# A change to a kernel

A Trainium2 kernel in raw Bass. Each change is traced through the code before it is run; then its result is given, and at the end why.

## The kernel

This version passes the check below. Parts that the changes do not touch are left out, as marked.

~~~python
import concourse.bass as bass
from concourse import mybir
from contextlib import ExitStack
def conv_attn_hybrid_kernel(nc, x, norm_w, norm_b, wq, bq, wk, bk, wv, bv_rows, wo, bo,
                            l1_wqT, l1_bq, l1_wkvT, l1_bkv_rows, router_w, router_b_rows,
                            expert_w, expert_b9, c_ident, c_center, c_mean, c_group, c_sel, c_lower,
                            c_edges, out):
    fp32, bf16, fp16, i32 = mybir.dt.float32, mybir.dt.bfloat16, mybir.dt.float16, mybir.dt.int32
    ALU = mybir.AluOpType
    ACT = mybir.ActivationFunctionType
    AX = mybir.AxisListType
    B, C, N = x.shape
    P = 128
    T = 512
    NCH = N // T
    NALL = B * NCH
    KT = N // P
    KG = 1024
    NG = N // KG
    SLOTS = (T // P) * NG
    HQ = 256
# ... lines 22 to 29 left out
    E = router_w.shape[1]
# ... lines 31 to 46 left out
    with ctx:
# ... lines 48 to 66 left out
        rw_s = sb("rw_s", [P, E])
# ... lines 68 to 97 left out
        tt = sb("tt", [P, 2, T])
# ... lines 99 to 108 left out
        t1 = sb("t1", [P, 2, T])
        lg, ex, em, gt = (sb(n, [P, 4, E]) for n in ("lg", "ex", "em", "gt"))
# ... lines 111 to 114 left out
        gT = sb("gT", [P, T], bf16)
        zg = sb("zg", [P, 2, T])
        osb = zg[:, 1, :]
        ob = sb("ob", [P, T])
        waste = sb("waste", [P, T], bf16)
        above, equal = (y[:, i * 4 * E * E:(i + 1) * 4 * E * E].rearrange("p (a n) -> p a n", a=4) for i in range(2))
        psS = pb("psS", [P, 2, KG])
        psO = pb("psO", [P, T])
        ps0 = pb("ps0", [P, T])
        ps1 = pb("ps1", [P, T])
        ps2 = pb("ps2", [P, T])
# ... lines 126 to 135 left out
        scores_ready, max_taken, max_joined, parts_scaled, probs_made = (
# ... lines 137 to 140 left out
        pv_done, heads_copied, layer0_out = (sem(n) for n in ("pv_done", "heads_copied", "layer0_out"))
        tokens_turned, summed, mean_made, squared, rsqrt_step = (
# ... lines 143 to 146 left out
        l1_q_made, l1_q_stored, l1_kv_made, l1_kv_stored, edges_masked, block_summed, window_added = (
            sem(n) for n in ("l1_q_made", "l1_q_stored", "l1_kv_made", "l1_kv_stored", "edges_masked",
                             "block_summed", "window_added"))
        window_scaled, attended, t1_ready, logits_made, gate_step, exps_made = (
            sem(n) for n in ("window_scaled", "attended", "t1_ready", "logits_made", "gate_step", "exps_made"))
        compared, tie_step, tied, weighed, part_step, parted = (
            sem(n) for n in ("compared", "tie_step", "tied", "weighed", "part_step", "parted"))
        gates_turned, gates_stored, gate_spread, gated, expert_done, result_ready, stored = (
            sem(n) for n in ("gates_turned", "gates_stored", "gate_spread", "gated", "expert_done",
# ... lines 156 to 160 left out
        late += [(dst[:, :], src) for dst, src in (
            (lower, c_lower), (wq1_s, l1_wqT), (wkv1_s, l1_wkvT), (bkv1_s, l1_bkv_rows), (rw_s, router_w),
# ... lines 163 to 166 left out
        def first_slot(n):
            return LEAD + SLOTS * n
        def side_slot(n):
            return first_slot(n) + SIDE_START - SLOTS
        SCORE_AT = {first_slot(n) + i: (n, i) for n in range(NALL) for i in range(SLOTS)}
        KEY_AT = {first_slot(NCH * b) - KEY_LEAD + g: (b, g) for b in range(B) for g in range(NG)}
        QUERY_AT = {max(0, first_slot(n) - QUERY_LEAD): n for n in range(NALL)}
        QUERY_LOW_AT = {slot + 1: n for slot, n in QUERY_AT.items()}
        VALUE_AT = {first_slot(NCH * b) + VALUE_SLOT + 2 * g: (b, g) for b in range(B) for g in range(NG)}
        PV_AT = {first_slot(n) + PV_START + UNIT * u + s: (n, u, s)
                 for n in range(NALL) for u in range(2) for s in range(UNIT)}
        SIDE_AT = {side_slot(n) + j: (n, j) for n in range(1, NALL + 4) for j in range(SLOTS)}
# ... lines 179 to 185 stand in the diff
        NORM_AT = {first_slot(NCH * b - 1) + NORM_SLOT + t: (b, t) for b in range(1, B) for t in range(NCH)}
        TOTAL_AT = {slot: (SLOTS * n + i) // NG for slot, (n, i) in SCORE_AT.items() if i % NG == NG - 1}
        RING = [("group", 0)]
        for slot in range(END):
            if slot in SCORE_AT:
                RING.append(("scores", SLOTS * SCORE_AT[slot][0] + SCORE_AT[slot][1]))
# ... lines 192 to 197 left out
        TURN = {job: r for r, job in enumerate(RING)}
        def bank(kind, i):
# ... lines 200 to 207 stand in the diff
                if b:
                    sp.wait_ge(q_made, NCH * (b - 1) + t + 1)
                    sp.wait_ge(v_made, NG * (b - 1) + t // 2 + 1)
                tile = slice(t * T, (t + 1) * T)
                sp.dma_start(h[:, tile], x[bass.ds(b, 1), :, tile].rearrange("a c n -> (a c) n")).then_inc(x_loaded[t], 16)
            def load_residual(n):
                if n >= 2:
                    sp.wait_ge(t1_ready, n - 1)
                c = n % NCH
                sp.dma_start(tt[:, n % 2, :], x[bass.ds(n // NCH, 1), :, c * T:(c + 1) * T].rearrange("a c n -> (a c) n")
                             ).then_inc(residual_loaded, 16)
            def store(m):
                sp.wait_ge(result_ready, m + 1)
                c = m % NCH
                sp.dma_start(out[bass.ds(m // NCH, 1), :, c * T:(c + 1) * T].rearrange("a c n -> (a c) n"),
                             ob[:, :]).then_inc(stored, 16)
            def turn(n, i):
                u, g = i // UNIT, i % NG
                k = SLOTS * n + i
# ... lines 227 to 234 left out
            for dst, src in early:
                sp.dma_start(dst, src).then_inc(consts_loaded, 16)
            sp.wait_ge(setup_step, SETUP_STEPS)
            for slot in range(END):
                if slot - DELAY in SCORE_AT:
                    turn(*SCORE_AT[slot - DELAY])
# ... lines 241 to 249 stand in the diff
        def rsqrt_seed(eng, s, step, base, k):
            eng.tensor_scalar(s[1].bitcast(i32), s[0].bitcast(i32), 1, None, ALU.logical_shift_right).then_inc(step, 1)
            eng.wait_ge(step, base + k + 1)
            eng.tensor_scalar(s[3].bitcast(i32), s[1].bitcast(i32), -1.0, RSQRT_SEED, ALU.mult, ALU.add).then_inc(step, 1)
            eng.tensor_scalar(s[0], s[0], -0.5, None, ALU.mult).then_inc(step, 1)
            return k + 3
        def rsqrt_newton(eng, s, step, base, k, halves):
            for _ in range(3):
                eng.wait_ge(step, base + k)
                eng.tensor_tensor(s[1], s[3], s[3], ALU.mult).then_inc(step, 1)
                eng.wait_ge(step, base + k + 1)
                eng.tensor_tensor(s[2], s[1], s[0], ALU.mult).then_inc(step, 1)
                eng.wait_ge(step, base + k + 2)
                eng.tensor_tensor(s[1], s[2], halves, ALU.add).then_inc(step, 1)
                eng.wait_ge(step, base + k + 3)
                eng.tensor_tensor(s[3], s[3], s[1], ALU.mult).then_inc(step, 1)
# ... lines 266 to 268 left out
        def _(pool):
# ... lines 270 to 273 left out
            def residual(m):
                pool.wait_ge(heads_copied, m + 1)
                pool.wait_ge(residual_loaded, 16 * (m + 1))
                nc.gpsimd.tensor_tensor(tt[:, m % 2, :], osb, tt[:, m % 2, :], ALU.add).then_inc(layer0_out, 1)
            def join_sums(t):
                p = t % 2
                pool.wait_ge(parts_scaled, t + 1)
                pool.wait_ge(probs_made, NG * t + NG)
                nc.gpsimd.tensor_tensor(prod[:, p, :], rowsum[:, p, :], rescale[:, p, :], ALU.mult).then_inc(total_made, 1)
                pool.wait_ge(total_made, 3 * t + 1)
                nc.gpsimd.tensor_tensor(prod[:, p, 0:2], prod[:, p, 0:2], prod[:, p, 2:4], ALU.add).then_inc(total_made, 1)
                pool.wait_ge(total_made, 3 * t + 2)
                nc.gpsimd.tensor_tensor(total[:, p:p + 1], prod[:, p, 0:1], prod[:, p, 1:2], ALU.add).then_inc(total_made, 1)
            def part_weights(t):
                p = t % 2
                pool.wait_ge(inverse_made, t + 1)
                nc.gpsimd.tensor_scalar(weight[:, p, :], rescale[:, p, :], inverse[:, p:p + 1], PTOP, ALU.mult,
                                        ALU.mult).then_inc(weights_made, 1)
            def ln_mean(k, m):
                pool.wait_ge(summed[k], m + 1)
                nc.gpsimd.tensor_scalar(nmean[k][:, :], tsum[k][:, :], -1.0 / C, None, ALU.mult).then_inc(mean_made[k], 1)
            def ln_rsqrt(k, m):
                s = [rsm[k][:, i, :] for i in range(4)]
                assert rsqrt_newton(nc.gpsimd, s, rsqrt_step[k], RSQRT_STEPS * m, 4, halves[:, :]) == RSQRT_STEPS
                if k == 0:
                    pool.wait_ge(rsqrt_step[0], RSQRT_STEPS * (m + 1))
                    nc.gpsimd.tensor_tensor(noff[:, :], nmean[0][:, :], s[3], ALU.mult).then_inc(offset_made, 1)
            def mask_edges(m):
                pool.wait_ge(l1_kv_stored, 2 * m + 2)
                for s in (0, 1):
                    last = nc.gpsimd.tensor_tensor(v3[:, :, 2 * s, :], v3[:, :, 1, :],
                                                   edges[:, s, :].unsqueeze(2).to_broadcast([P, 4, P]), ALU.mult)
                last.then_inc(edges_masked, 1)
            def break_ties(m):
                pool.wait_ge(compared, m + 1)
                nc.gpsimd.tensor_tensor(equal[:, :, :], equal[:, :, :],
                                        lower[:, :].unsqueeze(1).to_broadcast([P, 4, E * E]), ALU.mult).then_inc(tie_step, 1)
                pool.wait_ge(tie_step, m + 1)
                nc.gpsimd.tensor_tensor(above[:, :, :], above[:, :, :], equal[:, :, :], ALU.add).then_inc(tied, 1)
            def gate_parts(m):
# ... lines 314 to 316 left out
                part = [gparts[:, :, :].rearrange("p a (r n) -> p a r n", n=GROW)[:, :, :, q * E:(q + 1) * E]
                        for q in range(GPARTS)]
                nc.gpsimd.tensor_tensor(gt4[:, :, GPARTS, :], gt4[:, :, 0, :],
                                        rsm[1][:, 3, :].unsqueeze(2).to_broadcast([P, 4, E]), ALU.mult).then_inc(part_step, 1)
# ... lines 321 to 323 left out
                nc.gpsimd.tensor_tensor(gr[:, :, :, :], gt4[:, :, :, :], part[0], ALU.subtract).then_inc(part_step, 1)
                pool.wait_ge(part_step, 4 * m + 3)
# ... lines 326 to 350 stand in the diff
                if slot - 1 in TOTAL_AT:
                    part_weights(TOTAL_AT[slot - 1])
# ... lines 353 to 359 stand in the diff
                act.dma_start(dst, src).then_inc(consts_loaded, 16)
            act.wait_ge(consts_loaded, CONSTS)
            act.wait_ge(consts_made, 4)
            nc.scalar.activation(sel[GROWS:GROWS + E * GPARTS, :, :].rearrange("p a n -> p (a n)"), self32, ACT.Copy).then_inc(consts_made, 1)
            nc.scalar.activation(identb[:, :], ident[:, :], ACT.Copy).then_inc(consts_made, 1)
# ... lines 365 to 370 left out
            def normalise(b, t):
                if t == 0:
                    act.wait_ge(prep_step, PREP_STEPS * b + PREP_STEPS)
                tile = h[:, t * T:(t + 1) * T]
                nc.scalar.activation(tile, tile, ACT.Identity, bias=gsm[:, 6:7], scale=gsm[:, 5:6]).then_inc(h_ready, 1)
            def key_high(b, g):
                i = NG * b + g
                act.wait_ge(k_made, i + 1)
                nc.scalar.activation(kh[:, g * KG:(g + 1) * KG], bank("keys", i), ACT.Identity, bias=bk_c).then_inc(k_high, 1)
            def query_high(n):
                act.wait_ge(q_made, n + 1)
                nc.scalar.activation(qh[:, n % 2, :], ps1[:, :], ACT.Identity, bias=bq_c).then_inc(q_high, 1)
            def value_high(b, g):
                i = NG * b + g
                act.wait_ge(v_made, i + 1)
                nc.scalar.activation(vh[:, 8 * g:8 * g + 8, :], bank("values", i).rearrange("p (a n) -> p a n", a=8),
                                     ACT.Copy).then_inc(v_high, 1)
            def part_scales(n, i):
                t = (SLOTS * n + i) // NG
                act.wait_ge(max_joined, t + 1)
                nc.scalar.activation(rescale[:, t % 2, :], nb[:, t % 2, :], ACT.Exp, scale=-1.0,
                                     bias=nbm[:, t % 2:t % 2 + 1]).then_inc(parts_scaled, 1)
            def exponentiate(n, i):
# ... lines 394 to 398 left out
                nc.scalar.activation(probs[:, k % RP, :], bank("scores", k), ACT.Exp, scale=sc[:, :],
                                     bias=nb[:, t % 2, g:g + 1],
# ... lines 401 to 410 left out
            def copy_heads(n):
                act.wait_ge(pv_done, 2 * UNIT * (n + 1))
                if n >= 4:
                    act.wait_ge(expert_done, E * (n - 3))
                nc.scalar.activation(osb, psO[:, :], ACT.Identity, scale=vsc[:, :], bias=bo_c).then_inc(heads_copied, 1)
            def ln_sums(k, m):
                act.wait_ge(tokens_turned[k], m + 1)
                if m and k == 0:
                    act.wait_ge(scaled, m)
                if m and k == 1:
                    act.wait_ge(squared[1], m)
                for u in range(4):
                    part = slice(u * P, (u + 1) * P)
                    last = nc.scalar.activation(xt[k][:, part], ps0[:, part], ACT.Copy, accum_out=tsum[k][:, u:u + 1])
                last.then_inc(summed[k], 1)
            def ln_squares(k, m, dst):
                act.wait_ge(mean_made[k], m + 1)
                if k == 1 and m:
                    act.wait_ge(squared[1], m)
                    act.wait_ge(rsqrt_step[1], RSQRT_STEPS * (m - 1) + 1)
                for u in range(4):
                    part = slice(u * P, (u + 1) * P)
                    last = nc.scalar.activation(dst[:, part], xt[k][:, part], ACT.Square, bias=nmean[k][:, u:u + 1],
                                                accum_out=tsq[k][:, u:u + 1])
                last.then_inc(squared[k], 1)
            def ln_scale(m):
                act.wait_ge(offset_made, m + 1)
                for u in range(4):
                    part = slice(u * P, (u + 1) * P)
                    last = nc.scalar.activation(y[:, part], xt[0][:, part], ACT.Identity, scale=rsm[0][:, 3, u:u + 1],
                                                bias=noff[:, u:u + 1])
                last.then_inc(scaled, 1)
            def ln_store(m):
                act.wait_ge(norm_turned, m + 1)
                nc.scalar.activation(y[:, :], ps0[:, :], ACT.Copy).then_inc(normed, 1)
# ... lines 446 to 453 stand in the diff
                else:
                    for part in (0, 1):
                        last = nc.scalar.activation(mcur[:, part, :], mst[:, ring_slot(m, 1 + part), :], ACT.Copy,
                                                    scale=float(C) ** -0.5)
                last.then_inc(window_scaled, 1)
            def exp_logits(m):
                act.wait_ge(gate_step, GATE_STEPS * m + 4)
                nc.scalar.activation(ex[:, :, :], em[:, :, :], ACT.Exp).then_inc(exps_made, 1)
            def store_centred(i):
                act.wait_ge(centred, i + 1)
                dst = ew_s[:, 4 * i:4 * i + 4, :].rearrange("p a n -> p (a n)") if i < 2 else rw_s[:, :]
# ... lines 465 to 495 stand in the diff
                if slot - DELAY in SCORE_AT:
                    split_high(*SCORE_AT[slot - DELAY])
# ... lines 498 to 509 left out
                    store_centred(CENTRE_AT[slot])
                if slot in HEADS_AT:
                    copy_heads(HEADS_AT[slot])
# ... lines 513 to 519 stand in the diff
            def setup():
                k = 0
                def link(ins):
                    nonlocal k
                    ins.then_inc(setup_step, 1)
                    k += 1
                    dve.wait_ge(setup_step, k)
                dve.wait_ge(wv_turned, 1)
                link(v.tensor_copy(wv_t, ps0[:, 0:P]))
                link(v.tensor_copy(bv_c, ps1[:, 0:1]))
                dve.wait_ge(wvo_made, 1)
                link(v.tensor_copy(wvo_s[:, :], ps0[:, P:2 * P]))
                link(v.tensor_tensor(bo_c, bo_c, ps1[:, 1:2], ALU.add))
                dve.wait_ge(abs_made, 1)
                link(v.scalar_tensor_tensor(most, cabs[:, 0:1], XHAT_MAX, cabs[:, 1:2], ALU.mult, ALU.add))
# ... lines 535 to 562 left out
                def link(ins):
                    ins.then_inc(prep_step, 1)
                    link.k += 1
                    dve.wait_ge(prep_step, PREP_STEPS * b + link.k)
# ... lines 567 to 630 left out
            def ln_seed(k, m):
                dve.wait_ge(squared[k], m + 1)
                if k == 1 and m:
                    dve.wait_ge(parted, m)
                s = [rsm[k][:, i, :] for i in range(4)]
                v.tensor_scalar(s[0], tsq[k][:, :], 1.0 / C, LN_EPS, ALU.mult, ALU.add).then_inc(rsqrt_step[k], 1)
                dve.wait_ge(rsqrt_step[k], RSQRT_STEPS * m + 1)
                rsqrt_seed(v, s, rsqrt_step[k], RSQRT_STEPS * m, 1)
            def l1_keys_values(m, i):
                dve.wait_ge(l1_kv_made, 2 * m + i + 1)
                kv = ps0[:, :].rearrange("p (a n) -> p a n", a=2)
                v.tensor_tensor(k3[:, 2 * i:2 * i + 2, :], kv[:, :, 0:P],
                                bkv1_s[:, 0:P].unsqueeze(1).to_broadcast([P, 2, P]), ALU.add)
                v.tensor_tensor(v3[:, 2 * i:2 * i + 2, 1, :], kv[:, :, P:2 * P],
                                bkv1_s[:, P:2 * P].unsqueeze(1).to_broadcast([P, 2, P]), ALU.add).then_inc(l1_kv_stored, 1)
            def add_windows(m, i):
# ... lines 647 to 649 left out
                if m or i:
                    dve.wait_ge(window_added, 2 * m + i)
                if m % NCH == 0 and i == 0:
                    for part in (1, 2):
                        last = v.tensor_copy(mst[:, ring_slot(m, i + part), :], ps0[:, part * P:(part + 1) * P])
                    last.then_inc(window_added, 1)
                    return
                first = ring_slot(m, i)
                if first + 1 < WR:
                    have = mst[:, first:first + 2, :].rearrange("p a n -> p (a n)")
                    v.tensor_tensor(have, ps0[:, 0:2 * P], have, ALU.add)
                else:
                    for part in (0, 1):
                        have = mst[:, ring_slot(m, i + part), :]
                        v.tensor_tensor(have, ps0[:, part * P:(part + 1) * P], have, ALU.add)
# ... lines 665 to 671 stand in the diff
                    link.k += 1
                    dve.wait_ge(gate_step, GATE_STEPS * m + link.k)
                link.k = k0
                return link
            def gate_logits(m):
# ... lines 677 to 683 stand in the diff
                link(v.tensor_reduce(lm[:, :].unsqueeze(2), lg[:, :, :], AX.X, ALU.max))
                v.tensor_tensor(em[:, :, :], lg[:, :, :], lm[:, :].unsqueeze(2).to_broadcast([P, 4, E]),
                                ALU.subtract).then_inc(gate_step, 1)
            def gate_compare(m):
                dve.wait_ge(l1_q_made, min(m + 3, NALL))
                grid = [P, 4, E, E]
                other, own = lg[:, :, :].unsqueeze(2).to_broadcast(grid), lg[:, :, :].unsqueeze(3).to_broadcast(grid)
                v.tensor_tensor(above[:, :, :].rearrange("p a (e n) -> p a e n", e=E), other, own, ALU.is_gt)
                v.tensor_tensor(equal[:, :, :].rearrange("p a (e n) -> p a e n", e=E), other, own,
                                ALU.is_equal).then_inc(compared, 1)
            def gate_weights(m):
                dve.wait_ge(tied, m + 1)
                link = gate_chain(m, 4)
                link(v.tensor_reduce(rank[:, :, :].rearrange("p a n -> p (a n)").unsqueeze(2),
                                     above[:, :, :].rearrange("p a (e n) -> p (a e) n", e=E), AX.X, ALU.add))
                dve.wait_ge(exps_made, m + 1)
                link(v.scalar_tensor_tensor(gt[:, :, :], rank[:, :, :], 1.5, ex[:, :, :], ALU.is_lt, ALU.mult))
                link(v.tensor_reduce(es[:, :].unsqueeze(2), gt[:, :, :], AX.X, ALU.add))
                link(v.reciprocal(er[:, :], es[:, :]))
                thrice = [P, 4, GPARTS, E]
                v.tensor_tensor(gt4[:, :, 0:GPARTS, :], gt[:, :, :].unsqueeze(2).to_broadcast(thrice),
                                er[:, :].unsqueeze(2).unsqueeze(3).to_broadcast(thrice), ALU.mult).then_inc(weighed, 1)
                assert link.k == GATE_STEPS, link.k
            def gate_input(m, e):
                dve.wait_ge(gate_spread, E * m + e + 1)
                if e == 1:
# ... lines 710 to 745 stand in the diff
            dve.wait_ge(consts_loaded, CONSTS)
            dve.wait_ge(consts_made, 6)
# ... lines 748 to 750 left out
            for slot in range(END):
# ... lines 752 to 765 left out
                if slot in GROUP_AT:
                    copy_group_statistics(GROUP_AT[slot])
# ... lines 768 to 774 stand in the diff
        def _(pe):
            mm = nc.tensor.matmul
            pe.wait_ge(consts_loaded, CONSTS)
            pe.wait_ge(consts_made, 6)
            mm(ps1[:, 0:1], bv_s, ident[:, 0:1], start=True, stop=True)
            nc.tensor.transpose(ps0[:, 0:P], wv_s, ident[:, :]).then_inc(wv_turned, 1)
            pe.wait_ge(setup_step, 2)
            mm(ps1[:, 1:2], wo_s, bv_c, start=True, stop=True)
            mm(ps0[:, P:2 * P], wv_t, wo_s, start=True, stop=True).then_inc(wvo_made, 1)
            pe.wait_ge(abs_made, 4)
            pe.wait_ge(setup_step, 5)
            for i in range(3):
                last = mm(ps0[:, i:i + 1], wabs[:, i, :], most, start=True, stop=True)
            last.then_inc(bounds_made, 1)
            pe.wait_ge(setup_step, 7)
            mm(ps0[0:3, 0:P], bound, ident[:, :], start=True, stop=True).then_inc(bounds_turned, 1)
            pe.wait_ge(setup_step, 9)
            mm(ps0[:, 0:3], ones[0:3, :], amd, start=True, stop=True).then_inc(bounds_shared, 1)
            pe.wait_ge(setup_step, SETUP_STEPS)
            def bank_free(kind, i):
# ... lines 795 to 798 left out
                if before == "scores":
                    pe.wait_ge(probs_made, k + 1)
# ... lines 801 to 806 left out
            def group_statistics(b):
                bank_free("group", b)
                pe.wait_ge(prep_step, PREP_STEPS * b + NCH + 2)
                mm(bank("group", b)[:, 0:2], group[:, :], chst[:, :], start=True, stop=True).then_inc(group_summed, 1)
            def project_keys(b, g):
# ... lines 812 to 814 left out
                for u in range(2):
                    last = mm(bank("keys", i)[:, u * T:(u + 1) * T], wk_s[:, :], h[:, g * KG + u * T:g * KG + (u + 1) * T],
# ... lines 817 to 824 left out
            def project_values(b, g):
                i = NG * b + g
                bank_free("values", i)
                for u in range(8):
                    at = g * KG + u * P
                    last = mm(bank("values", i)[:, u * P:(u + 1) * P], h[:, at:at + P], wvo_s[:, :], start=True, stop=True)
                last.then_inc(v_made, 1)
            def scores(n, i):
# ... lines 833 to 839 left out
                dst = bank("scores", k)
                query = slice(i // NG * P, (i // NG + 1) * P)
                for q, key, first, final in ((qh, kh, True, False), (qh, kl, False, False), (ql, kh, False, True)):
                    for half in range(KG // T):
                        at = g * KG + half * T
                        last = mm(dst[:, half * T:(half + 1) * T], q[:, n % 2, query], key[:, at:at + T],
                                  start=first, stop=final)
                last.then_inc(scores_ready, 1)
            def values(n, u, s):
# ... lines 849 to 857 left out
                dst = psO[:, u * HQ:(u + 1) * HQ]
                for w in range(4):
# ... lines 860 to 863 left out
                    last = mm(dst, vl[:, kt, :], high, start=False, stop=(kt == KT - 1))
                last.then_inc(pv_done, 1)
            def turn_tokens(k, m, src, ready):
                pe.wait_ge(ready, m + 1)
                if k == 0 and m >= 2:
                    pe.wait_ge(summed[1], m - 1)
                for u in range(4):
                    last = nc.tensor.transpose(ps0[:, u * P:(u + 1) * P], src[:, u * P:(u + 1) * P], ident[:, :])
                last.then_inc(tokens_turned[k], 1)
            def turn_norm(m):
                pe.wait_ge(scaled, m + 1)
                for u in range(4):
                    last = nc.tensor.transpose(ps0[:, u * P:(u + 1) * P], y[:, u * P:(u + 1) * P], ident[:, :])
                last.then_inc(norm_turned, 1)
            def l1_queries(m):
                pe.wait_ge(l1_kv_stored, 2 * m + 2)
                mm(ps0[:, :], wq1_s[:, :], y[:, :], start=True, stop=True).then_inc(l1_q_made, 1)
            def l1_keys_values(m, i):
                pe.wait_ge(normed, m + 1)
                if i:
                    pe.wait_ge(l1_kv_stored, 2 * m + 1)
                for u in range(2):
                    last = mm(ps0[:, 2 * u * P:2 * (u + 1) * P], y[:, (2 * i + u) * P:(2 * i + u + 1) * P],
                              wkv1_s[:, :], start=True, stop=True)
                last.then_inc(l1_kv_made, 1)
            def l1_block(m, i):
                pe.wait_ge(edges_masked, m + 1)
                pe.wait_ge(l1_q_stored, m + 1)
                if i:
                    pe.wait_ge(window_added, 2 * m + 1)
                for u in range(2):
                    last = mm(ps0[:, 0:3 * P], k3[:, 2 * i + u, :],
                              v3[:, 2 * i + u, :, :].rearrange("p a n -> p (a n)"), start=(u == 0), stop=(u == 1))
# ... lines 897 to 902 stand in the diff
                              start=True, stop=True)
                last.then_inc(attended, 1)
# ... lines 905 to 914 stand in the diff
                    pe.wait_ge(centred_stored, i)
                src = ew_s[:, 4 * i:4 * i + 4, :].rearrange("p a n -> p (a n)") if i < 2 else rw_s[:, :]
# ... lines 917 to 966 stand in the diff
                    scores(*SCORE_AT[slot])
                if slot in KEY_AT:
# ... lines 969 to 975 left out
                if slot in CENTRE_AT:
                    centre(CENTRE_AT[slot])
# ... lines 978 to 984 stand in the diff
    from concourse.bass_utils import run_bass_kernel_spmd
    def arr(name):
        return np.ascontiguousarray(inputs[name])
# ... lines 988 to 1033 left out
~~~

## The check

Each version is built for the chip and then run in the instruction-level simulator with its race detector on. The run must end, and the outputs must be finite and agree with the reference within bounds. A version can fail by a data race, a semaphore race, a deadlock, NaN or inf, wrong values, a read of memory that it has not written, or a refusal by the build. The simulator fills memory that was never written with NaN and refuses most reads of bytes that still belong to an earlier tile.

## Change 1, to the kernel above

~~~diff
--- before.py
+++ after.py
@@ -179,7 +179,28 @@
         CENTRE_AT = {first_slot(0) + 8 + 2 * i: i for i in range(3)}
         HEADS_AT = {first_slot(n) + PV_START + 2 * UNIT - 1: n for n in range(NALL)}
         RESIDUAL_AT = {first_slot(n) + SIDE_START - 2: n for n in range(NALL)}
-        END = side_slot(NALL + 3) + 11
+        STEPS = {"residual": (1, 0), "turn0": (1, 1), "squares0": (1, 2), "norm0": (1, 3), "scale0": (1, 5), "back0": (1, 6),
+                 "pair0": (1, 7), "pair1": (1, 8), "queries": (1, 9), "block0": (1, 10), "block1": (1, 11),
+                 "sums": (2, 12), "attend": (2, 13), "turn1": (2, 15), "sums1": (3, 0), "squares1": (3, 3), "norm1": (3, 5),
+                 "router": (3, 9), "logits": (3, 10), "compare": (3, 11), "weights": (3, 12), "parts": (3, 13),
+                 "gates": (3, 15), "store_gates": (3, 15), "bias": (4, 0), "result": (4, 9), "store": (4, 10)}
+        STEPS.update({f"spread{e}": (4, e) for e in range(E)})
+        STEPS.update({f"expert{e}": (4, e + 1) for e in range(E)})
+        LAST = NALL - 1
+        CLOSER = {LAST - 1: {"router": (3, 6), "logits": (3, 7), "compare": (3, 8), "weights": (3, 9), "parts": (3, 9),
+                             "gates": (3, 10), "store_gates": (3, 10)},
+                  LAST: {"sums": (2, 0), "attend": (2, 1), "turn1": (2, 2), "sums1": (2, 4), "squares1": (2, 6),
+                         "norm1": (2, 11), "router": (2, 11), "logits": (2, 12), "compare": (2, 13), "weights": (2, 14),
+                         "parts": (2, 14), "gates": (2, 15), "store_gates": (3, 8), "bias": (3, 10), "result": (4, 2),
+                         "store": (4, 3)}}
+        CLOSER[LAST].update({f"spread{e}": (3 + (9 + e) // SLOTS, (9 + e) % SLOTS) for e in range(E)})
+        CLOSER[LAST].update({f"expert{e}": (3 + (10 + e) // SLOTS, (10 + e) % SLOTS) for e in range(E)})
+        DUE = {}
+        for m in range(NALL):
+            for step in STEPS:
+                lag, j = CLOSER.get(m, {}).get(step, STEPS[step])
+                DUE.setdefault((m + lag, j), {})[step] = m
+        END = side_slot(NALL + 3) + 4
         LOAD_AT = {first_slot(NCH * (b - 1) + t) + (-4 if t else 8): (b, t) for b in range(1, B) for t in range(NCH)}
         STAT_AT = {first_slot(NCH * (b - 1) + t) + (STAT_SLOT if t else 12): (b, t) for b in range(1, B) for t in range(NCH)}
         GROUP_AT = {first_slot(NCH * b - 1) + GROUP_SLOT: b for b in range(1, B)}
@@ -200,8 +221,10 @@
             return psS[:, TURN[kind, i] % 2, :]
         def ring_slot(m, i):
             return ((NB + 2) * (m // NCH) + 2 * (m % NCH) + i) % WR
-        def has(n, lag):
-            return lag <= n < NALL + lag
+        def t1_of(m):
+            return t1[:, m % 2, :] if m < LAST else h[:, 0:T]
+        def gate_bank(m):
+            return ps2 if m < LAST - 1 else psS[:, 0, 0:T]
         @block.sync
         def _(sp):
             def load_x(b, t):
@@ -241,9 +264,9 @@
                 if slot in LOAD_AT:
                     load_x(*LOAD_AT[slot])
                 if slot in SIDE_AT:
-                    n, j = SIDE_AT[slot]
-                    if j == 10 and has(n, 4):
-                        store(n - 4)
+                    due = DUE.get(SIDE_AT[slot], {})
+                    if "store" in due:
+                        store(due["store"])
                 if slot in RESIDUAL_AT:
                     load_residual(RESIDUAL_AT[slot])
             sp.wait_ge(stored, 16 * NALL)
@@ -326,25 +349,23 @@
                 nc.gpsimd.tensor_copy(part[1], gr[:, :, :, :]).then_inc(part_step, 1)
                 pool.wait_ge(part_step, 4 * m + 4)
                 nc.gpsimd.tensor_tensor(part[2], gr[:, :, :, :], part[1], ALU.subtract).then_inc(parted, 1)
-            def side(n, j):
-                if has(n, 1):
-                    if j == 0:
-                        residual(n - 1)
-                    if j == 1:
-                        ln_mean(0, n - 1)
-                    if j == 3:
-                        ln_rsqrt(0, n - 1)
-                    if j == 9:
-                        mask_edges(n - 1)
-                if has(n, 3):
-                    if j == 0:
-                        ln_mean(1, n - 3)
-                    if j == 5:
-                        ln_rsqrt(1, n - 3)
-                    if j == 11:
-                        break_ties(n - 3)
-                    if j == 13:
-                        gate_parts(n - 3)
+            def side(due):
+                if "residual" in due:
+                    residual(due["residual"])
+                if "turn0" in due:
+                    ln_mean(0, due["turn0"])
+                if "norm0" in due:
+                    ln_rsqrt(0, due["norm0"])
+                if "queries" in due:
+                    mask_edges(due["queries"])
+                if "sums1" in due:
+                    ln_mean(1, due["sums1"])
+                if "norm1" in due:
+                    ln_rsqrt(1, due["norm1"])
+                if "compare" in due:
+                    break_ties(due["compare"])
+                if "parts" in due:
+                    gate_parts(due["parts"])
             pool.wait_ge(consts_loaded, CONSTS)
             pool.wait_ge(consts_made, 6)
             for slot in range(END):
@@ -353,7 +374,7 @@
                 if slot in TOTAL_AT:
                     join_sums(TOTAL_AT[slot])
                 if slot in SIDE_AT:
-                    side(*SIDE_AT[slot])
+                    side(DUE.get(SIDE_AT[slot], {}))
         @block.scalar
         def _(act):
             for dst, src in late:
@@ -446,8 +467,10 @@
             def l1_query(m):
                 act.wait_ge(l1_q_made, m + 1)
                 nc.scalar.activation(q1[:, m % 2, :], ps0[:, :], ACT.Identity, bias=bq1_c).then_inc(l1_q_stored, 1)
-            def scale_window(m, tiles_added):
-                act.wait_ge(window_added, 2 * tiles_added)
+            def scale_window(m):
+                act.wait_ge(window_added, 2 * min(m + 2, NALL))
+                if m == LAST:
+                    act.wait_ge(attended, m)
                 first = ring_slot(m, 1)
                 if first + 1 < WR:
                     last = nc.scalar.activation(mcur[:, :, :], mst[:, first:first + 2, :], ACT.Copy, scale=float(C) ** -0.5)
@@ -465,31 +488,30 @@
                 nc.scalar.activation(dst, ps2[:, 0:dst.shape[1]], ACT.Copy).then_inc(centred_stored, 1)
             def store_gates(m):
                 act.wait_ge(gates_turned, m + 1)
-                nc.scalar.activation(gT[:, :], ps2[:, 0:T // 2].bitcast(bf16), ACT.Copy).then_inc(gates_stored, 1)
-            def side(n, j):
-                if has(n, 1):
-                    if j == 1:
-                        ln_sums(0, n - 1)
-                    if j == 2:
-                        ln_squares(0, n - 1, y)
-                    if j == 5:
-                        ln_scale(n - 1)
-                    if j == 6:
-                        ln_store(n - 1)
-                    if j == 9:
-                        l1_query(n - 1)
-                if has(n, 2):
-                    if j == 12:
-                        scale_window(n - 2, min(n, NALL))
-                if has(n, 3):
-                    if j == 0:
-                        ln_sums(1, n - 3)
-                    if j == 3:
-                        ln_squares(1, n - 3, waste)
-                    if j == 10:
-                        exp_logits(n - 3)
-                    if j == 15:
-                        store_gates(n - 3)
+                if m >= LAST - 1:
+                    act.wait_ge(gate_spread, E * m)
+                nc.scalar.activation(gT[:, :], gate_bank(m)[:, 0:T // 2].bitcast(bf16), ACT.Copy).then_inc(gates_stored, 1)
+            def side(due):
+                if "turn0" in due:
+                    ln_sums(0, due["turn0"])
+                if "squares0" in due:
+                    ln_squares(0, due["squares0"], y)
+                if "scale0" in due:
+                    ln_scale(due["scale0"])
+                if "back0" in due:
+                    ln_store(due["back0"])
+                if "queries" in due:
+                    l1_query(due["queries"])
+                if "sums" in due:
+                    scale_window(due["sums"])
+                if "sums1" in due:
+                    ln_sums(1, due["sums1"])
+                if "squares1" in due:
+                    ln_squares(1, due["squares1"], waste)
+                if "logits" in due:
+                    exp_logits(due["logits"])
+                if "store_gates" in due:
+                    store_gates(due["store_gates"])
             for t in range(NCH):
                 normalise(0, t)
             for slot in range(END):
@@ -513,7 +535,7 @@
                 if slot in NORM_AT:
                     normalise(*NORM_AT[slot])
                 if slot in SIDE_AT:
-                    side(*SIDE_AT[slot])
+                    side(DUE.get(SIDE_AT[slot], {}))
         @block.vector
         def _(dve):
             v = nc.vector
@@ -665,7 +687,7 @@
                 v.tensor_copy(mst[:, ring_slot(m, i + 2), :], ps0[:, 2 * P:3 * P]).then_inc(window_added, 1)
             def l1_residual(m):
                 dve.wait_ge(attended, m + 1)
-                v.tensor_tensor(t1[:, m % 2, :], ps0[:, :], tt[:, m % 2, :], ALU.add).then_inc(t1_ready, 1)
+                v.tensor_tensor(t1_of(m), ps0[:, :], tt[:, m % 2, :], ALU.add).then_inc(t1_ready, 1)
             def gate_chain(m, k0):
                 def link(ins):
                     ins.then_inc(gate_step, 1)
@@ -677,7 +699,7 @@
                 dve.wait_ge(logits_made, m + 1)
                 link = gate_chain(m, 0)
                 dve.wait_ge(rsqrt_step[1], RSQRT_STEPS * (m + 1))
-                link(v.tensor_tensor(lg[:, :, :], ps2[:, 0:4 * E].rearrange("p (a n) -> p a n", a=4),
+                link(v.tensor_tensor(lg[:, :, :], gate_bank(m)[:, 0:4 * E].rearrange("p (a n) -> p a n", a=4),
                                      rsm[1][:, 3, :].unsqueeze(2).to_broadcast([P, 4, E]), ALU.mult))
                 link(v.tensor_tensor(lg[:, :, :], lg[:, :, :],
                                      rb_s[:, :].unsqueeze(1).to_broadcast([P, 4, E]), ALU.add))
@@ -710,36 +732,38 @@
                     dve.wait_ge(layer0_out, min(m + 4, NALL))
                 if e >= 2:
                     dve.wait_ge(expert_done, E * m + e - 1)
-                v.tensor_tensor(zg[:, e % 2, :], ps2[:, :], t1[:, m % 2, :], ALU.mult).then_inc(gated, 1)
+                v.tensor_tensor(zg[:, e % 2, :], ps2[:, :], t1_of(m), ALU.mult).then_inc(gated, 1)
             def result(m):
                 dve.wait_ge(expert_done, E * m + E)
                 if m:
                     dve.wait_ge(stored, 16 * m)
-                v.tensor_tensor(ob[:, :], ps1[:, :], t1[:, m % 2, :], ALU.add).then_inc(result_ready, 1)
-            def side(n, j):
-                if has(n, 4):
-                    if j < E:
-                        gate_input(n - 4, j)
-                    if j == 9:
-                        result(n - 4)
-                if has(n, 1):
-                    if j == 3:
-                        ln_seed(0, n - 1)
-                    if j in (7, 8):
-                        l1_keys_values(n - 1, j - 7)
-                    if j in (10, 11):
-                        add_windows(n - 1, j - 10)
-                if has(n, 3):
-                    if j == 5:
-                        ln_seed(1, n - 3)
-                    if j == 10:
-                        gate_logits(n - 3)
-                    if j == 11:
-                        gate_compare(n - 3)
-                    if j == 12:
-                        gate_weights(n - 3)
-                if has(n, 2) and j == 13:
-                    l1_residual(n - 2)
+                v.tensor_tensor(ob[:, :], ps1[:, :], t1_of(m), ALU.add).then_inc(result_ready, 1)
+            def side(due):
+                for e in range(E):
+                    if f"spread{e}" in due:
+                        gate_input(due[f"spread{e}"], e)
+                if "result" in due:
+                    result(due["result"])
+                if "norm0" in due:
+                    ln_seed(0, due["norm0"])
+                if "pair0" in due:
+                    l1_keys_values(due["pair0"], 0)
+                if "pair1" in due:
+                    l1_keys_values(due["pair1"], 1)
+                if "block0" in due:
+                    add_windows(due["block0"], 0)
+                if "block1" in due:
+                    add_windows(due["block1"], 1)
+                if "norm1" in due:
+                    ln_seed(1, due["norm1"])
+                if "logits" in due:
+                    gate_logits(due["logits"])
+                if "compare" in due:
+                    gate_compare(due["compare"])
+                if "weights" in due:
+                    gate_weights(due["weights"])
+                if "attend" in due:
+                    l1_residual(due["attend"])
             for t in range(NCH):
                 tile_statistics(0, t)
             channel_statistics(0)
@@ -768,7 +792,7 @@
                 if slot - 1 in GROUP_AT:
                     group_norm(GROUP_AT[slot - 1])
                 if slot in SIDE_AT:
-                    side(*SIDE_AT[slot])
+                    side(DUE.get(SIDE_AT[slot], {}))
                 if slot in QUERY_LOW_AT:
                     query_low(QUERY_LOW_AT[slot])
         @block.tensor
@@ -897,6 +921,8 @@
                 last.then_inc(block_summed, 1)
             def l1_attend(m):
                 pe.wait_ge(window_scaled, m + 1)
+                if m:
+                    pe.wait_ge(summed[1], m)
                 pe.wait_ge(l1_q_stored, m + 1)
                 for i in range(2):
                     last = mm(ps0[:, 2 * i * P:2 * (i + 1) * P], mcur[:, i, :], q1[:, m % 2, 2 * i * P:2 * (i + 1) * P],
@@ -905,10 +931,12 @@
             def router(m):
                 pe.wait_ge(t1_ready, m + 1)
                 pe.wait_ge(centred_stored, 3)
-                if m:
+                if m >= LAST - 1:
+                    pe.wait_ge(probs_made, SLOTS * NALL)
+                elif m:
                     pe.wait_ge(gated, E * m)
                 for u in range(4):
-                    last = mm(ps2[:, u * E:(u + 1) * E], t1[:, m % 2, u * P:(u + 1) * P], rw_s[:, :], start=True, stop=True)
+                    last = mm(gate_bank(m)[:, u * E:(u + 1) * E], t1_of(m)[:, u * P:(u + 1) * P], rw_s[:, :], start=True, stop=True)
                 last.then_inc(logits_made, 1)
             def centre(i):
                 if i:
@@ -917,50 +945,56 @@
                 mm(ps2[:, 0:src.shape[1]], y[:, 0:P], src, start=True, stop=True).then_inc(centred, 1)
             def turn_gates(m):
                 pe.wait_ge(parted, m + 1)
-                dst = ps2[:, 0:T // 2].bitcast(bf16)
+                dst = gate_bank(m)[:, 0:T // 2].bitcast(bf16)
                 for u in range(4):
                     last = nc.tensor.transpose(dst[:, u * P:(u + 1) * P], gparts[:, u, :], identb[:, :])
                 last.then_inc(gates_turned, 1)
             def expert_bias(m):
                 pe.wait_ge(gates_stored, m + 1)
                 pe.wait_ge(q_low, min(m + 6, NALL))
+                if m == LAST:
+                    pe.wait_ge(result_ready, m)
                 mm(ps1[:, :], eb_s[:, :], gT[:, :], start=True, stop=False)
             def spread_gate(m, e):
-                if e:
+                if m or e:
                     pe.wait_ge(gated, E * m + e)
+                pe.wait_ge(gates_stored, m + 1)
                 mm(ps2[:, :], sel[:, e, :], gT[:, :], start=True, stop=True).then_inc(gate_spread, 1)
             def expert(m, e):
                 pe.wait_ge(gated, E * m + e + 1)
                 mm(ps1[:, :], ew_s[:, e, :], zg[:, e % 2, :], start=False, stop=(e == E - 1)).then_inc(expert_done, 1)
-            def side(n, j):
-                if has(n, 4):
-                    if j == 0:
-                        expert_bias(n - 4)
-                    if j < E:
-                        spread_gate(n - 4, j)
-                    if 1 <= j <= E:
-                        expert(n - 4, j - 1)
-                if has(n, 3):
-                    if j == 9:
-                        router(n - 3)
-                    if j == 15:
-                        turn_gates(n - 3)
-                if has(n, 1):
-                    if j == 1:
-                        turn_tokens(0, n - 1, tt[:, (n - 1) % 2, :], layer0_out)
-                    if j == 6:
-                        turn_norm(n - 1)
-                    if j in (7, 8):
-                        l1_keys_values(n - 1, j - 7)
-                    if j == 9:
-                        l1_queries(n - 1)
-                    if j in (10, 11):
-                        l1_block(n - 1, j - 10)
-                if has(n, 2):
-                    if j == 13:
-                        l1_attend(n - 2)
-                    if j == 15:
-                        turn_tokens(1, n - 2, t1[:, n % 2, :], t1_ready)
+            def side(due):
+                if "bias" in due:
+                    expert_bias(due["bias"])
+                for e in range(E):
+                    if f"spread{e}" in due:
+                        spread_gate(due[f"spread{e}"], e)
+                    if e and f"expert{e - 1}" in due:
+                        expert(due[f"expert{e - 1}"], e - 1)
+                if f"expert{E - 1}" in due:
+                    expert(due[f"expert{E - 1}"], E - 1)
+                if "router" in due:
+                    router(due["router"])
+                if "gates" in due:
+                    turn_gates(due["gates"])
+                if "turn0" in due:
+                    turn_tokens(0, due["turn0"], tt[:, due["turn0"] % 2, :], layer0_out)
+                if "back0" in due:
+                    turn_norm(due["back0"])
+                if "pair0" in due:
+                    l1_keys_values(due["pair0"], 0)
+                if "pair1" in due:
+                    l1_keys_values(due["pair1"], 1)
+                if "queries" in due:
+                    l1_queries(due["queries"])
+                if "block0" in due:
+                    l1_block(due["block0"], 0)
+                if "block1" in due:
+                    l1_block(due["block1"], 1)
+                if "attend" in due:
+                    l1_attend(due["attend"])
+                if "turn1" in due:
+                    turn_tokens(1, due["turn1"], t1_of(due["turn1"]), t1_ready)
             group_statistics(0)
             for slot in range(END):
                 if slot in SCORE_AT:
@@ -978,7 +1012,7 @@
                 if slot in PV_AT:
                     values(*PV_AT[slot])
                 if slot in SIDE_AT:
-                    side(*SIDE_AT[slot])
+                    side(DUE.get(SIDE_AT[slot], {}))
 def kernel(**inputs):
     import numpy as np
     import concourse.bacc as bacc
~~~

### Trace

1. Hunks in order.
- Schedule tables: `STEPS`, `CLOSER`, `DUE`, shorter `END`. Tiles `LAST-1` and `LAST` get earlier slots.
- `t1_of(m)`: tile `LAST` uses `h[:, 0:T]`. `gate_bank(m)`: tiles `LAST-1` and `LAST` use `psS[:, 0, 0:T]` instead of `ps2`.
- sync: `store` through `DUE`.
- Pool: `side(due)`.
- Scalar: `scale_window` gains `attended`; `store_gates` gains `gate_spread` and reads `gate_bank`; `side(due)`.
- Vector: `l1_residual`, `gate_logits`, `gate_input`, `result` use the new names; `side(due)`.
- Tensor: `l1_attend` gains `summed[1]`; `router` swaps `gated` for `probs_made` at the last two tiles; `turn_gates` uses `gate_bank`; `expert_bias` gains `result_ready`; `spread_gate` gains `gates_stored` and `gated`; `side(due)`.

2. Sizes. The old slots run to j = 15, and the result at j = 9 follows experts at 1..E. `above` and `equal` each take 4·E·E columns of a T-wide `y`, which fits E = 8. SLOTS = 16 gives NG = 4, N = 4096, NCH = 8. B is not printed; B = 2 gives NALL = 16, LAST = 15. The tail argument below needs only the last two tiles.

3. Slots as (side index, j).
- Tile 13: router (16,9), gates and store (16,15), spreads (17,0..7), experts (17,1..8), result (17,9).
- Tile 14: attend (16,13), turn1 (16,15), sums1 (17,0), squares1 (17,3), norm1 (17,5), router (17,6), logits (17,7), compare (17,8), weights and parts (17,9), gates and store_gates (17,10), bias and spread0 (18,0), result (18,9).
- Tile 15: sums (17,0), attend (17,1), turn1 (17,2), sums1 (17,4), squares1 (17,6), norm1 and router (17,11), logits (17,12), compare (17,13), weights and parts (17,14), gates (17,15), store_gates (18,8), spreads (18,9)..(19,0), experts (18,10)..(19,1), bias (18,10), result (19,2), store (19,3).
`END = side_slot(19) + 4` includes (19,3). No step has two tiles in one slot, so no `DUE` entry is overwritten.

4. Is `ps0` safe for attend(15)? turn1(14) wrote it at (16,15), and ScalarE reads it in sums1(14). `pe.wait_ge(summed[1], m)` with m = 15 needs exactly that increment. For a middle tile m = 5, attend at (7,13) follows sums1(4) at (7,0). On ScalarE at (17,0), `scale_window(15)` comes before `ln_sums(1,14)`; it waits `window_added` 32, from (16,11), and `attended` 15, from (16,13). Neither depends on sums1(14), and the second protects `mcur`.

5. Is `h[:, 0:T]` free at (17,1)? `l1_residual(15)` waits `attended` 16. The Trainium skill's TensorE page says matmuls complete in program order, so every projection reading `h` is finished, and the normalise writes came before those projections. `h` is loaded from x by an uncast sync DMA, so its dtype matches x. The readers are the turn and router behind `t1_ready` 16, and VectorE behind `gate_spread`. The move is needed, since `t1[:, 1, :]` is read by result(13) at (17,9).

6. Norm state of slot 1. `ln_sums(1,15)` waits `squared[1]` 15 before overwriting `xt[1]`; that squares step had waited `mean_made` 15, so `tsum[1]` is read. `ln_squares(1,15)` waits `rsqrt_step[1]` at tile 14's first seed step, so `tsq[1]` is read. `ln_seed(1,15)` waits `parted` 15, from Pool at (17,9), so `rsm[1]` is released.

7. `y` as `above`/`equal`: `gate_compare(14)` waits `l1_q_made` min(17,16) = 16, from (16,9). compare(15) comes after weights(14) on VectorE. That overlap is covered.

8. `ps1`: bias(14) at (18,0) needs result(13) to have read it. In slot (17,9) VectorE's `side` issues result before weights; weights(14) leads through `weighed`, `parted`, `gates_turned` to `gates_stored` 15, which bias waits for. bias(15) waits `result_ready` 15 explicitly. In (18,10) the bias precedes expert0 in the PE `side`.

9. `psS` entry by router(14): `pe.wait_ge(probs_made, SLOTS * NALL)` = 256, one per exponentiate, as `probs_made >= NG*t+NG` implies. The attention of tile 15 is finished before side index 16, since residual(15) at (16,0) needs its heads. All score reads are behind it, and the wait is satisfiable.

10. Reuse of `psS[:, 0, 0:T]` by tile 15. The bank carries logits(14), then gates(14), then logits(15), then gates(15). logits(14) to gates(14): `turn_gates(14)` waits `parted` 15, which follows VectorE's read. Sound.

11. gates(14) to logits(15). The writer is `router(15)` on PE at (17,11): `mm(gate_bank(m)[:, u * E:(u + 1) * E], ...)`, columns 0..31. The reader is ScalarE `store_gates(14)` at (17,10), reading `gate_bank(m)[:, 0:T // 2]`, columns 0..255 of the same bank. Which wait puts the read before the write? router(15) waits:
- `t1_ready` 16, set at (17,1) by VectorE;
- `centred_stored` 3, set long before;
- `probs_made` 256, met before router(14).
None is raised at or after `store_gates(14)`. The old `pe.wait_ge(gated, E * m)` sits in the `elif m` branch and is skipped for m = 15; through spread it would have implied `gates_stored`.

12. Could an earlier PE wait cover it? Just before router(15), PE runs `turn_gates(14)` at (17,10), waiting only `parted` 15. The spreads (17,0..7) belong to tile 13 and wait `gates_stored` 14, not 15. expert(13,7) at (17,8) waits `gated` 112. The first PE wait for `gates_stored` 15 is expert_bias(14) at (18,0), after the router. Scores, keys, queries and PV are over by this slot, so the unprinted PE lines supply no wait here. PE can issue router(15) straight after the transposes, while ScalarE starts its copy only once `gates_turned` 15 arrives. Nothing orders them, and they touch the same bytes. The PSUM page also makes a simultaneous TensorE write and ScalarE read of one bank and quadrant a collision.

13. gates(15) after store_gates(14): exp_logits(15) follows it on ScalarE, and `weighed` 16 waits `exps_made` 16, so that pair is ordered. Likewise `gparts`: logits(15) comes after turn_gates(14) on PE, which precedes `weighed` 16.

14. Hangs: `store_gates(14)` waits `gate_spread` 112, from (17,7). `store_gates(15)` waits 120, from (18,7). spread(15,0) waits `gated` 120, from (18,7), and `gates_stored` 16, from (18,8). spread(0,0) waits only `gates_stored` 1. All producers are issued earlier, so no cycle appears.

15. Weighing: schedule, norm state, `h` reuse and counts hold. The single fault is step 11: router(15) overwrites the bank from which ScalarE copies tile 14's turned gates, with no order. Corrupted gates would also be possible, but the race detector should report the unordered pair first. The forecast is a data race on `psS` bank 0.

Verdict before the run: it fails with a data race (chance of passing: 5 in 100).

### Result

The version failed with a data race.

~~~text
PsumBankConflict: PSUM bank conflict (core 0): Activation READ(psS) and the earlier PE WRITE(psS) both use PSUM bank 0, partitions 0-31, and nothing orders them: the earlier instruction is PE instruction #10919 and engine Activation is only synchronized with PE instructions through #10918.
Prior Instruction I-29095 :  PE Matmult wait:S[probs_made]>=512 out=[dt.float32@psS_set:[[2048, 128], [1, 8]]] in=[dt.float32@rw_s_set:[[8, 128], [1, 8]], dt.float32@h_set:[[4096, 128], [1, 128]]] start_tensor_calc=True stop_tensor_calc=True tile_size=(128, 128) tile_position=(0, 0) 
Current Instruction I-9387 : ACT Activation wait:S[gate_spread]>=240 out=[dt.bfloat16@gT_set:[[512, 128], [1, 512]]] in=[dt.bfloat16@psS_set:[[4096, 128], [1, 512]], 0, 1, 0] func=ActivationFunctionType.Copy  update:S[gates_stored]++1
~~~

## Trying a fix

Step 11 found this race. The trace assumed NALL = 16. Here 512 = SLOTS * NALL and 240 = E * m with E = 8 make NALL 32. PE #10919, reading `h`, is `router(31)`; the Activation is `store_gates(30)`. `router(31)` must wait until that copy is done.

~~~diff
--- before.py
+++ after.py
@@ -934,4 +934,6 @@
                 if m >= LAST - 1:
                     pe.wait_ge(probs_made, SLOTS * NALL)
+                    if m == LAST:
+                        pe.wait_ge(gates_stored, m)
                 elif m:
                     pe.wait_ge(gated, E * m)
~~~

The count 31 of `gates_stored` arrives when `store_gates(30)` has read the bank, so `router(31)` writes afterwards. The copy needs `gates_turned` 31 and `gate_spread` 240, both produced by PE in earlier slots, so no cycle appears. The last increment of `gates_stored` follows the counted ones on ScalarE. The remaining risk is a second fault in the closing slots, hidden by this one; the printed waits around `ps1`, `ps2`, `gT` and `zg` look complete. Chance of passing: 90 in 100.

The patched version passed the check.

The pass bears out the race between `store_gates(30)` and `router(31)` and shows no second fault in the simulator; the patched version was not run on a chip. The patch cures the fault with the order it needs. It gives up only the overlap of that copy with the last tile's router and the PE work queued behind it. All of the change stays, and the printed lines show no other place to mend.

## Why change 1 failed

A bank and quadrant that one engine reads may be rewritten by another only when the write is ordered after that read, for instance by a wait that counts the read directly or through a chain of other waits. The message states it as nothing ordering the pair. The Trainium skill's PSUM page adds that a TensorE write meeting a ScalarE read on one bank and quadrant raises `PSUM_COLLISION` and can return wrong data.

Before the change, `gated` implied the previous tile's spreads, hence its `gates_stored`. A chip would be harmed when the two meet, and an early write would corrupt gates anyway (chip: not run).

The trace in hindsight. Steps 11 and 12 decided it, and both hold in their argument: no wait on PE covered the copy before the last tile's router.

Step 2's guess "B = 2 gives NALL = 16, LAST = 15" did not hold: `NALL` is 32, B is 4 and `LAST` is 31, so the closing tiles and their side indices are 16 higher. Hence the `probs_made` count of 256 in steps 9 and 11 should be 512, step 14's `gate_spread` 112 should be 240, and the other semaphore counts given for the closing tiles in steps 4 to 14, except `centred_stored` 3, rise likewise. The lags and the order between steps survive the shift. The guess of E = 8 is confirmed by the row of `rw_s_set`.

The patched version's pass supports steps 4 to 10, 13 and 14 in the simulator only: the reuse of `h`, the norm state and the hang checks.

To carry over. When a buffer's reuse moves to another PSUM bank and its guard is swapped for one about the bank's former user, check every write after the first against the reads of the contents that it replaces in that bank.
